# A change to a kernel

A Trainium2 kernel in raw Bass. Each change is traced through the code before it is run; then its result is given, and at the end why.

## The inputs

From the reference program:

~~~python
kernel_name = 'mk_recurrent_d1_jaxref_r4_9406a7'
_drawn_inputs = setup_inputs
def setup_inputs(seed: int=0):
    np.random.seed(seed)
    _w = jnp.asarray
    def _L0_attn_setup():
        import jax, jax.numpy as jnp
        import numpy as np
        import math
        EMBED_DIM = 256
        NUM_HEADS = 16
        HEAD_DIM = EMBED_DIM // NUM_HEADS
        key = jax.random.key(seed)
        ks = jax.random.split(key, 5)
        B, S, D = (2, 512, EMBED_DIM)
        s = 1.0 / math.sqrt(D)
        x = jax.random.normal(ks[0], (B, S, D), dtype=jnp.float32)
        W_qkv = jax.random.normal(ks[1], (3 * D, D), dtype=jnp.float32) * s
        b_qkv = jax.random.normal(ks[2], (3 * D,), dtype=jnp.float32) * 0.01
        W_out = jax.random.normal(ks[3], (D, D), dtype=jnp.float32) * s
        b_out = jax.random.normal(ks[4], (D,), dtype=jnp.float32) * 0.01
        return {'x': x, 'W_qkv': W_qkv, 'b_qkv': b_qkv, 'W_out': W_out, 'b_out': b_out}
    _L0_attn_in = _L0_attn_setup()
    def _L0_ffn_setup():
        import jax, jax.numpy as jnp
        import numpy as np
        B, S, H = (2, 1024, 256)
        I = 128
        E = 8
        TOPK = 2
        NGROUP = 2
        TOPK_GROUP = 1
        ROUTED_SCALE = 1.0
        def _silu(x):
            return x * jax.nn.sigmoid(x)
        key = jax.random.key(seed)
        ks = jax.random.split(key, 9)
        def w(k, shape, s=0.05):
            return jax.random.normal(k, shape, dtype=jnp.float32) * s
        return {'hidden_states': jax.random.normal(ks[0], (B, S, H), dtype=jnp.float32), 'router_weight': w(ks[1], (E, H)), 'correction_bias': w(ks[2], (E,)), 'w_gate': w(ks[3], (E, H, I)), 'w_up': w(ks[4], (E, H, I)), 'w_down': w(ks[5], (E, I, H)), 'sw_gate': w(ks[6], (H, I)), 'sw_up': w(ks[7], (H, I)), 'sw_down': w(ks[8], (I, H))}
    _L0_ffn_in = _L0_ffn_setup()
    _d = {'L0_attn_x': _L0_attn_in['x'], 'L0_attn_W_qkv': _L0_attn_in['W_qkv'], 'L0_attn_b_qkv': _L0_attn_in['b_qkv'], 'L0_attn_W_out': _L0_attn_in['W_out'], 'L0_attn_b_out': _L0_attn_in['b_out'], 'L0_ffn_router_weight': _L0_ffn_in['router_weight'], 'L0_ffn_correction_bias': _L0_ffn_in['correction_bias'], 'L0_ffn_w_gate': _L0_ffn_in['w_gate'], 'L0_ffn_w_up': _L0_ffn_in['w_up'], 'L0_ffn_w_down': _L0_ffn_in['w_down'], 'L0_ffn_sw_gate': _L0_ffn_in['sw_gate'], 'L0_ffn_sw_up': _L0_ffn_in['sw_up'], 'L0_ffn_sw_down': _L0_ffn_in['sw_down']}
    _x0 = _d['L0_attn_x']
    _d['L0_attn_x'] = jax.random.normal(jax.random.fold_in(jax.random.key(seed), 1), (4, 2048, 256), dtype=_x0.dtype)
    del _x0
    return _d
def setup_inputs(seed=0):
    import zlib
    import numpy as np
    out = dict(_drawn_inputs(seed))
    spreads = {}
    factors = {'L0_attn_b_qkv': 35.608,
     'L0_attn_b_out': 44.359,
     'L0_ffn_correction_bias': 14.972,
     'L0_ffn_router_weight': 3.602}
    for name, (base, spread) in spreads.items():
        noise = np.random.default_rng([zlib.crc32(name.encode()), seed]).standard_normal(out[name].shape)
        drawn = base * np.exp(spread * noise) if base else spread * noise
        out[name] = jnp.asarray(drawn.astype(out[name].dtype))
    for name, factor in factors.items():
        out[name] = (out[name] * factor).astype(out[name].dtype)
    return out
~~~

## The kernel

This version passes the check below. Parts that the changes do not touch are left out, as marked.

~~~python
import collections
import itertools
from contextlib import ExitStack
import numpy as np
import concourse.bass as bass
from concourse import mybir
ALU = mybir.AluOpType
ACT = mybir.ActivationFunctionType
AX = mybir.AxisListType
RMAX = bass.bass_isa.ReduceOp.max
F32 = mybir.dt.float32
BF16 = mybir.dt.bfloat16
F16 = mybir.dt.float16
U16 = mybir.dt.uint16
I32 = mybir.dt.int32
P = 128
B, S, D = 4, 2048, 256
H, HD = 16, 16
E, I = 8, 128
# ... lines 20 to 22 left out
TB = 512
NBLK = B * S // TB
BPB = S // TB
TT = TB // P
# ... lines 27 to 32 left out
ROWS = R0 + PAIRS * HD
# ... lines 34 to 38 left out
TILE_IN = 256
TILES_IN = 2 * B * S // TILE_IN + E
SLOTS_IN = TILES_IN * TILE_IN
WGU = 2 * DC * I
WROW = WGU + D
# ... lines 44 to 54 stand in the diff
VW = 32
EXPERTS = (E, *range(E))
LIFT = 32.0
LEAST_RECIP, MOST_RECIP = 2.0 ** -100, 2.0 ** 48
# ... lines 59 to 64 left out
HALF = 64
REACH = (128, 192, 256, 256, 320, 448, 576, 832, 1152, 1600)
UNDER = 32.0
SUMS = HD + 1
def bf16_parts(a):
    parts, rest = [], np.asarray(a, np.float32)
    for _ in range(3):
        part = (rest.view(np.uint32) & np.uint32(0xFFFF0000)).view(np.float32)
        parts.append(part)
        rest = (rest - part).astype(np.float32)
    return parts
def f16_parts(a):
    parts, rest = [], np.asarray(a, np.float32)
    for _ in range(3):
        part = rest.astype(np.float16)
        parts.append(part.astype(np.float32))
# ... lines 81 to 91 left out
    whole = lambda c: not diag - P < c < diag
# ... lines 93 to 111 left out
def plan():
    chunks, steps, at = [], [], {}
    for n in range(BH):
        limited = n % H < len(REACH)
        pairs = limited and 2 * REACH[n % H] + P <= TB
# ... lines 117 to 151 left out
def constants():
# ... lines 153 to 159 left out
        for n, part in enumerate(bf16_parts(slope[h:h + 1])):
# ... lines 161 to 164 left out
    side = np.ones((ROWS, 1), np.float32)
# ... lines 166 to 169 left out
    low = (np.arange(E)[None, :] < np.arange(E)[:, None]).astype(np.float32)
# ... lines 171 to 173 left out
        for n, part in enumerate(f16_parts(slope[h:h + 1] * np.float32(SLOPE_AT))):
# ... lines 175 to 180 left out
    turn = np.ones((P, 1), np.float32)
    turn[BIAS:BIAS + RB] = turn[HALF + BIAS:HALF + BIAS + RB] = -1.0
    head_sum = np.zeros((P, DC, VW), np.float32)
    head_sum[:, :, 0:H] = head_of
    limit = np.full((H, KT, KT), 2.0 ** 42, np.float32)
    tiles_off = np.abs(np.arange(KT)[:, None] - np.arange(KT)[None])
    for h, reach in enumerate(REACH):
# ... lines 188 to 190 left out
    return {
        "q_rows": as_bf16(q_rows).reshape(H * RS, S),
        "k_rows": as_bf16(k_rows).reshape(H * R0, S),
        "fold": (-2 * np.maximum(j[None] - k[:, None], 0)).astype(np.float32),
        "slopes": np.tile(slope[None], (P, 1)),
        "side": side,
        "head_of": head_of,
        "chosen": (np.arange(P) % VW == HD).astype(np.float32).reshape(P, 1),
        "lower": np.tile(low.reshape(1, E, E), (P, 1, 1)),
        "ident": np.eye(P, dtype=np.float32),
# ... lines 201 to 203 left out
        "turn": turn,
        "spread": as_bf16(np.tile(np.ascontiguousarray(np.transpose(head_of, (2, 1, 0))).reshape(1, H, DC * P), (3, 1, 1))).reshape(3 * H, DC * P),
        "head_sum": as_bf16(head_sum),
        "decay": decay,
# ... lines 208 to 214 stand in the diff
        "limit": (limit * np.float32(SCORE)).astype(np.float32),
    }
class Room:
    def __init__(self, nc, ctx, tag, keep):
        self.nc, self.ctx, self.tag, self.held = nc, ctx, tag, keep["held"]
    def sb(self, name, shape, dt=F32):
        return self.ctx.enter_context(self.nc.sbuf_tensor(f"{name}_{self.tag}", shape, dt))
    def ps(self, name, shape, dt=F32):
        return self.ctx.enter_context(self.nc.psum_tensor(f"{name}_{self.tag}", shape, dt))
# ... lines 224 to 227 left out
class Steps:
    def __init__(self, engine, sem, per):
        self.engine, self.sem, self.per = engine, sem, per
    def begin(self, turn):
        self.turn, self.k = turn, 0
    def __call__(self, ins):
        self.k += 1
        ins.then_inc(self.sem, 1)
        self.engine.wait_ge(self.sem, self.turn * self.per + self.k)
    def end(self):
        assert self.k == self.per, (self.k, self.per)
def tokens_stage(nc, a, keep):
    gate_all = keep["gate_all"]
    with ExitStack() as ctx:
# ... lines 242 to 359 left out
        with nc.Block() as block:
            @block.sync
            def _(sp):
                def load_x(j):
                    sp.dma_start(x_raw[:, j % 3], block_rows(x_rows, j)).then_inc(x_in[j % 3], 16)
                def store_parts(j, ks):
                    b, g = divmod(j, BPB)
                    cols = slice(g * TB, (g + 1) * TB)
                    for k in ks:
                        m = ORDER[k]
                        first = b * H + 8 * (m % DC)
                        dst = (q_stack if m < DC else k_stack)[first:first + 8, :, cols]
                        sp.wait_ge(part1, 4 * j + k + 1)
                        sp.wait_ge(part2, 4 * j + k + 1)
                        for n, part in enumerate((0, 0, 1) if m < DC else (0, 1, 0)):
                            sp.dma_start(dst[:, n * HD + 1:(n + 1) * HD + 1, :], parts[:, k, part, :]).then_inc(parts_out[k], 16)
# ... lines 376 to 393 left out
                def load_ahead(j):
# ... lines 395 to 401 left out
                    elif j == AHEAD + 1:
                        for dst, src in ((keep["turn"], a["turn"]), (keep["decay"], a["decay"])):
                            sp.dma_start(dst[:], src).then_inc(keep["consts_in"], 16)
# ... lines 405 to 409 left out
                with nc.allow_non_contiguous_dma(reason="512 biases, once"):
                    for group, sem in ((first_loads, raw_in), (loads, loaded)):
                        for dst, src in group:
                            sp.dma_start(dst, src).then_inc(sem, 16)
# ... lines 414 to 418 left out
                for j in range(NBLK):
# ... lines 420 to 425 left out
                    if j == 0:
                        for dst, src in expert_loads:
                            sp.dma_start(dst, src).then_inc(raw_e_in, 16)
# ... lines 429 to 445 left out
            def _(pe):
                def turn(j):
# ... lines 448 to 454 left out
                def chunks(j, ms):
# ... lines 456 to 503 left out
                def down(j):
# ... lines 505 to 547 left out
            def _(act):
                def high(n, dst, src):
                    nc.scalar.activation(dst, src, ACT.Copy, scale=scale[:, n:n + 1]).then_inc(w_high, 1)
                def size(dst, src):
                    nc.scalar.activation(dst, src, ACT.Abs).then_inc(sized, 1)
# ... lines 553 to 785 left out
def store_head(engine, keep, n, sems):
    par, width = n % 2, block_of(n)
    weighted = keep["weighted"].rearrange("(n r) s -> n r s", r=HD)
    dst = weighted[n].rearrange("r (j g c) -> r g j c", g=BPB, c=width)
    line = keep["sums"][n + H:n + H + 1, :].rearrange("o (j g c) -> o g j c", g=BPB, c=width)
    for g in range(BPB):
        rows = keep["out"][par][VW * g:VW * g + SUMS, :]
        engine.dma_start(dst[:, g], rows[0:HD].rearrange("r (j c) -> r j c", c=width)).then_inc(sems[par], 16)
        engine.dma_start(line[:, g], rows[HD:SUMS].rearrange("r (j c) -> r j c", c=width)).then_inc(sems[par], 16)
def store_inverse(engine, keep, b, sem):
    for n in range(3):
        dst = keep["turned"][(3 * b + n) * H:(3 * b + n + 1) * H, :].rearrange("h (e c) -> (h e) c", c=D)
        engine.dma_start(dst, keep["recip_parts"][:, n, :]).then_inc(sem, 16)
# ... lines 799 to 809 left out
    at = Steps(dve, keep["inverted"], 6)
# ... lines 811 to 822 left out
def store_constant(engine, a, keep, b, n, sem):
# ... lines 824 to 826 left out
    dst, src = ((q_stack[rows, BIAS:HALF, :], a["q_const"]), (k_stack[rows, BIAS:HALF, :], a["k_const"]), (k_stack[rows, 0, :], a["k_shift"]))[n]
    engine.dma_start(dst, src).then_inc(sem, 16)
def load_head(engine, keep, n):
    par = n % 2
    for dst, stack in ((keep["K"][par], keep["k_stack"]), (keep["Q"][par], keep["q_stack"])):
        rows = stack[n * HALF:(n + 1) * HALF, :]
        for half in range(2):
            engine.dma_start(dst[HALF * half:HALF * (half + 1), :], rows).then_inc(keep["stacks_in"][par], 16)
def load_v(engine, keep, n):
    par = n % 2
    b, h = divmod(n, H)
# ... lines 838 to 840 left out
def attend_stage(nc, a, keep):
    CHUNKS, STEPS, AT = plan()
    NC, NS = len(CHUNKS), len(STEPS)
    FOLDS = [0, *itertools.accumulate(len(c.folds) for c in CHUNKS)]
    FIRST_CHUNK = [min(i for i, c in enumerate(CHUNKS) if c.head == n) for n in range(BH)] + [NC]
    LAST_STEP = [max(i for i, s in enumerate(STEPS) if s.head == n) for n in range(BH)]
    READ_AT = [None, *(STEPS[CHUNKS[FIRST_CHUNK[n]].step].chunks[-1] for n in range(1, BH))]
    assert all(last % 2 == 1 for last in LAST_STEP)
    ENDS = [*itertools.accumulate(c.width for c in CHUNKS)]
    BATCH = ENDS[NC - 1] // B
    due = lambda first, gap, count, c: min(count, max(0, (ENDS[c] - first) // gap + 1))
# ... lines 852 to 854 left out
    for g in range(NS):
        alone = len(STEPS[g].chunks) == 1
        second = alone and g % 2 == 1 and len(STEPS[g - 1].chunks) == 1
# ... lines 858 to 861 left out
        halves_in[n] = [halves_in[n][0], g + 1] if second else [g + 1, halves_in[n][1]] if alone else [g + 1, g + 1]
    last_of = lambda c: STEPS[CHUNKS[c].step].chunks[-1]
    ROUTE_AT = [c for c in range(ROUTE_FROM, FIRST_CHUNK[H]) if (c % 2 == 0 if CHUNKS[c].head < 4 else CHUNKS[c].head > 6 or c == last_of(c))]
    PREFIX_AT = [ROUTE_AT[turn] for turn in PREFIX_TURNS]
# ... lines 866 to 883 stand in the diff
    GAPS = [st.chunks[0] for st in STEPS]
    LIST_AT = [next(c for c in GAPS if c >= LIST_FROM + GROUP * (g + 1) + 2) for g in range(GROUPS)]
    assert len(set(LIST_AT)) == GROUPS
    with ExitStack() as ctx:
        r = Room(nc, ctx, "att", keep)
        Q, V_raw, decay, turn, ident = (keep[n] for n in ("Q", "V_raw", "decay", "turn", "ident"))
# ... lines 890 to 895 left out
        limit = keep["o"][0:H, 3, 1, 0:KT * KT].rearrange("p (i k) -> p i k", k=KT)
        pair = keep["o"][0:H, 3, 1, KT * KT:KT * KT + 3 * B * KT].rearrange("p (n b t) -> p n b t", n=3, b=B)
        room, product, square = (keep["o"][0:H, n].rearrange("p c n -> p (c n)").rearrange("p (b i k) -> p b i k", b=B, k=KT) for n in range(3))
        within = keep["within"]
# ... lines 900 to 914 stand in the diff
        xs = early[:, 3 * WROW:3 * WROW + 4 * D].rearrange("p (n t d) -> p n t d", t=2, d=D)
        free = 3 * WROW + 4 * D
        xT = early[:, free:free + DC * TILE_IN].bitcast(F16).rearrange("p (s c n) -> p s c n", s=2, c=DC)
        hid = early[:, free + DC * TILE_IN:free + (DC + 1) * TILE_IN]
        ys = r.sb("ys", [P, 2, 2, D])
# ... lines 920 to 922 left out
        starts = r.sb("starts", [P, TILES_IN])
        lane = r.sb("lane", [P, 1])
        later = r.sb("later", [P, P], BF16)
        every = r.sb("every", [P, P], BF16)
        scratch = [keep["o"][:, u, c].rearrange("p (t e) -> p t e", e=E) for u in range(BPB) for c in range(DC)]
        rank, comb, slot, pick, same, *run = scratch[:7]
        score = keep["logits"][:]
        choice = xs.rearrange("p n t d -> p (n t d)")[:, 0:NT * E].rearrange("p (t e) -> p t e", e=E)
        duo = ys[:].rearrange("p n t d -> p (n t d)")[:, 0:NT * 12].rearrange("p (t k) -> p t k", k=6)
        beside = ys[:].rearrange("p n t d -> p (n t d)")[:, NT * 12:NT * 16]
        group = beside[:, 0:NT * 2]
        gmask = beside[:, NT * 2:NT * 4].rearrange("p (t k) -> p t k", k=2)
        beat = early[:, 0:3 * WROW].bitcast(BF16)[:, 0:NT * E * E].rearrange("p (t e f) -> p t e f", e=E, f=E)
        behind = early[:, free + TILES_IN * E:free + TILES_IN * E + 3 * NT]
        wsum = behind[:, 0:NT]
        spot = behind[:, NT:3 * NT].rearrange("p (n t) -> p n t", n=2)
        th = r.sb("th", [P, TILE_IN])
        chosen = th[:].bitcast(BF16).rearrange("p (t e) -> p t e", e=E)
        size = r.sb("size", [P, E])
        size_int = r.sb("size_int", [P, E], I32)
# ... lines 943 to 953 left out
        expd = r.sem("expd")
# ... lines 955 to 964 left out
        spotted, listed, order_step, order_ready = r.sem("spotted"), r.sem("listed"), r.sem("order_step"), r.sem("order_ready")
# ... lines 966 to 970 left out
        ys_out = [r.sem(f"ys_out{n}") for n in range(2)]
        mix_in = [r.sem(f"mix_in{n}") for n in range(PAIRS_AHEAD)]
        half_mixed, mixed = r.sem("half_mixed"), r.sem("mixed")
# ... lines 974 to 976 left out
        per_token = lambda t: t.unsqueeze(1).broadcast_to([P, NT, E])
        per_choice = lambda t: t.unsqueeze(2).broadcast_to([P, NT, E])
        route_loads = [(limit, a["limit"]), (lower[:], a["lower"]), (starts[:], a["starts"]), (lane[:], a["lane"]), (lanes[:], a["lanes"]),
                       (places[:], a["places"]), (tile_of[:], a["tile_of"]),
                       (later[:].bitcast(U16), a["later"]), (every[:].bitcast(U16), a["every"]),
                       (b_c[:], a["correction_bias"].rearrange("(o n) -> o n", o=1).broadcast_to([P, E]))]
        q_rows = keep["q_stack"].rearrange("(n r) s -> n r s", r=HALF)
# ... lines 984 to 990 stand in the diff
            @block.sync
            def _(sp):
                def load_sums(b):
# ... lines 994 to 1001 left out
                for dst, src in route_loads:
                    sp.dma_start(dst, src).then_inc(route_loaded, 16)
# ... lines 1004 to 1007 left out
                for n in range(BH):
                    b, h = divmod(n, H)
# ... lines 1010 to 1033 left out
                sp.wait_ge(mixed, NT)
# ... lines 1035 to 1039 left out
            def _(pool):
                index = lambda ap: bass.IndirectOffsetOnAxis(ap=ap, axis=0)
                def load_tile(i):
                    if i > 2:
                        pool.wait_ge(ff_down, i - 2)
                    nc.gpsimd.indirect_dma_start(w[:, i % 3, :], None, keep["w_rows"], index(keep["owner"][:, i:i + 1])).then_inc(w_in[i % 3], 16)
                    if i > 1:
                        pool.wait_ge(ff_turned, i - 1)
                    for t in range(2):
# ... lines 1049 to 1063 stand in the diff
                load_tile(1)
                for i in range(TILES_IN):
                    if i + 2 < TILES_IN:
# ... lines 1067 to 1075 stand in the diff
                    chunk = CHUNKS[c]
                    n, par = chunk.head, chunk.head % 2
                    if c == FIRST_CHUNK[n]:
                        pe.wait_ge(stacks_in[par], 64 * (n // 2 + 1))
                        pe.wait_ge(k_turned, n + 1)
                    if c >= SLOTS:
                        pe.wait_ge(expd, c + 1 - SLOTS)
                    todo = [[(off + x0 - q0, k, x0, x1, side) for x0, x1, side in pieces(n % H, q0, q1, k)] for _, off, k, q0, q1 in chunk.runs]
                    for turn in itertools.zip_longest(*todo):
                        for bank, piece in enumerate(turn):
                            if piece is None:
                                continue
                            off, k, x0, x1, side = piece
                            rows = slice(HALF * bank, HALF * bank + (BIAS if side is None else HALF))
                            at = bank * TB + off
                            mm = pe.matmul(SC[:, c % SLOTS, at:at + x1 - x0], K[par][side or 0][rows, k * P:(k + 1) * P],
                                           Q[par][rows, x0:x1], start=True, stop=True)
                    mm.then_inc(scored, 1)
                def weighted_sum(s):
                    step = STEPS[s]
# ... lines 1096 to 1100 left out
                    pe.wait_ge(expd, step.chunks[-1] + 1)
                    pe.wait_ge(faded, FOLDS[step.chunks[-1] + 1])
# ... lines 1103 to 1149 left out
                def down(i):
# ... lines 1151 to 1179 left out
            def _(act):
                def gate_tanh(i):
# ... lines 1182 to 1184 left out
                    nc.scalar.activation(th[:], F[:, 0:TILE_IN], ACT.Tanh, scale=halve[:, 0:1]).then_inc(ff_tanh, 1)
                for c, chunk in enumerate(CHUNKS):
                    act.wait_ge(scored, c + 1)
                    home, side = PLACE[chunk.step]
# ... lines 1189 to 1191 left out
                    nc.scalar.activation(probs[home][:, side + chunk.base:side + chunk.base + chunk.width],
                                         SC[:, c % SLOTS, start:start + chunk.width], ACT.Exp, scale=1 / SCORE).then_inc(expd, 1)
# ... lines 1194 to 1196 left out
            def _(dve):
# ... lines 1198 to 1200 left out
                def turn_k(n):
                    dve.wait_ge(stacks_in[n % 2], 64 * (n // 2 + 1))
                    v.tensor_scalar(K[n % 2][1][:], K[n % 2][0][:], turn[:], None, ALU.mult).then_inc(k_turned, 1)
# ... lines 1204 to 1206 left out
                def fade(c):
                    chunk = CHUNKS[c]
                    dve.wait_ge(expd, c + 1)
                    home, side = PLACE[chunk.step]
                    for _, _, k in chunk.folds:
                        at = side + AT[chunk.head, k] + k * P - window(chunk.head, k)[0]
# ... lines 1213 to 1235 left out
                def take_order():
                    dve.wait_ge(listed, GROUPS)
                    v.tensor_copy(in_tile, F[:, 0:2 * TILES_IN]).then_inc(order_step, 1)
                    dve.wait_ge(order_step, 1)
# ... lines 1240 to 1246 stand in the diff
                    if i > 0:
                        dve.wait_ge(ff_down, i)
                    v.scalar_tensor_tensor(out=hid[:], in0=th[:], scalar=1.0, in1=F[:, 0:TILE_IN],
                                           op0=ALU.add, op1=ALU.mult).then_inc(ff_half, 1)
                    dve.wait_ge(ff_half, i + 1)
                    v.scalar_tensor_tensor(out=hid[:], in0=F[:, TILE_IN:2 * TILE_IN], scalar=halve[:, 1:2], in1=hid[:],
                                           op0=ALU.mult, op1=ALU.mult).then_inc(ff_hid, 1)
# ... lines 1254 to 1268 stand in the diff
                    of_query = lambda n: pair[:, n].unsqueeze(3).broadcast_to(wide)
                    of_key = lambda n: pair[:, n].unsqueeze(2).broadcast_to(wide)
                    dve.wait_ge(peaks_in, 48)
# ... lines 1272 to 1287 left out
                def route():
# ... lines 1289 to 1321 left out
                    v.tensor_scalar(chosen[:], rank, 1.5, None, ALU.is_lt).then_inc(marked, 1)
# ... lines 1323 to 1337 left out
                    while d < NT:
                        v.tensor_copy(run[1 - par][:, 0:d, :], run[par][:, 0:d, :])
                        at(v.tensor_tensor(run[1 - par][:, d:NT, :], run[par][:, d:NT, :], run[par][:, 0:NT - d, :], ALU.add))
                        yield
                        par, d = 1 - par, 2 * d
                    at(v.tensor_scalar(size[:], run[par][:, NT - 1, :], TILE_IN - 1.0, None, ALU.add))
                    at(v.tensor_copy(size_int[:], size[:]))
                    at(v.tensor_scalar(size_int[:], size_int[:], -TILE_IN, None, ALU.bitwise_and))
# ... lines 1346 to 1359 left out
                    yield
                    at(v.tensor_reduce(spot[:, 0, :], pick, AX.X, ALU.min))
                    yield
                    at(v.scalar_tensor_tensor(out=pick, in0=rank, scalar=1.5, in1=slot, op0=ALU.is_lt, op1=ALU.mult))
# ... lines 1364 to 1372 stand in the diff
                    yield
                    at(v.tensor_tensor(past, starts[:].unsqueeze(2).broadcast_to([P, TILES_IN, E]),
                                       end[:].unsqueeze(1).broadcast_to([P, TILES_IN, E]), ALU.is_ge))
                    yield
                    at(v.tensor_reduce(expert[:], past, AX.X, ALU.add))
                    yield
                    at(v.tensor_scalar(expert[:], expert[:], E - 1.0, float(P), ALU.min, ALU.mult))
                    at(v.tensor_scalar(expert[:], expert[:], lane[:], None, ALU.add))
                    v.tensor_copy(keep["owner"][:], expert[:]).then_inc(routed, 1)
                    yield
                    for n in range(2):
                        at(v.tensor_tensor(same, slot, per_choice(spot[:, n, :]), ALU.is_equal))
# ... lines 1385 to 1387 left out
                        at(v.tensor_reduce(keep["share"][:, n, :], same, AX.X, ALU.add))
                        yield
                    at.end()
                def listing():
                    for g in range(GROUPS):
                        if g > 1:
                            dve.wait_ge(listed, g - 1)
                        for k in range(GROUP):
                            t, n = divmod(GROUP * g + k, 2)
                            mark = marks[:, g % 2, k]
# ... lines 1398 to 1404 stand in the diff
                dve.wait_ge(consts_in, 32)
                turn_k(0)
                for n in range(2):
                    ins = v.memset(V[n][:], 1.0)
# ... lines 1409 to 1419 left out
                for n in range(BH):
                    b, h = divmod(n, H)
                    chunks = range(FIRST_CHUNK[n], FIRST_CHUNK[n + 1])
                    half = len(chunks) // 2
                    for i, c in enumerate(chunks):
                        if CHUNKS[c].folds:
                            fade(c)
                        if c in ROUTE_AT:
                            next(routing, None)
                        if c >= LIST_FROM:
                            next(marking, None)
# ... lines 1431 to 1451 left out
def deliver_stage(nc, a, keep, out_dram):
# ... lines 1453 to 1457 left out
    with ExitStack() as ctx:
# ... lines 1459 to 1481 left out
        with nc.Block() as block:
# ... lines 1483 to 1508 left out
            def _(act):
                def gate(j):
# ... lines 1511 to 1613 left out
def general_tokens_stage(nc, a, keep):
    x_all, gate_all = keep["x_all"], keep["gate_all"]
    with ExitStack() as ctx:
# ... lines 1617 to 1742 left out
        with nc.Block() as block:
            @block.sync
            def _(sp):
                def load_x(j):
                    sp.dma_start(x_all[:, bass.ds(j * TT, TT), :], x_rows[bass.ds(j * TB, TB), :].rearrange("(t p) d -> p t d", p=P)).then_inc(x_in, 16)
                def store_parts(b, g):
                    j = b * BPB + g
                    for k, m in enumerate(ORDER):
                        dst = (q_parts if m < DC else k_parts)[bass.ds(b * H + 8 * (m % DC), 8), :, :, g * TB:(g + 1) * TB]
# ... lines 1752 to 1754 left out
                        for n in range(3):
                            sp.dma_start(dst[:, n], parts[:, k % 2, n, :]).then_inc(parts_out[k % 2], 16)
# ... lines 1757 to 1764 left out
                with nc.allow_non_contiguous_dma(reason="512 biases, once"):
                    for group, sem in ((first_loads, raw_in), (gu_loads[:4], raw_gu_in[0]), (gu_loads[4:], raw_gu_in[1]), (loads, loaded)):
                        for dst, src in group:
                            sp.dma_start(dst, src).then_inc(sem, 16)
# ... lines 1769 to 1783 left out
            def _(pe):
# ... lines 1785 to 1794 left out
                def down(j, e):
# ... lines 1796 to 1804 left out
                def turn(j):
# ... lines 1806 to 1812 left out
                def chunks(par, ms):
# ... lines 1814 to 1895 left out
            def _(act):
                def high(n, dst, src):
                    nc.scalar.activation(dst, src, ACT.Copy, scale=scale[:, n:n + 1]).then_inc(w_high, 1)
                def size(dst, src):
                    nc.scalar.activation(dst, src, ACT.Abs).then_inc(sized, 1)
# ... lines 1901 to 1962 left out
            def _(dve):
# ... lines 1964 to 1984 left out
                def tile_of(j, t):
# ... lines 1986 to 2032 left out
                def weigh(j, e):
                    dve.wait_ge(down_mm, NE * j + e + 1 + 1)
                    dve.wait_ge(added, NE * j + e)
                    for t in range(TT):
                        x = EXPERTS[e]
                        acc = gate_all[:, bass.ds(j * TT + t, 1), :].rearrange("p o d -> p (o d)")
# ... lines 2039 to 2117 left out
                for c in range(DC):
                    dve.wait_ge(w_high, 2 + c + 1)
                    low = w_gu[:, 1, c].rearrange("p w e i -> p (w e i)")
                    high = w_gu[:, 0, c].rearrange("p w e i -> p (w e i)")
# ... lines 2122 to 2135 left out
def general_load_stacks(engine, a, keep, n, Q, K, sem, shifted=True):
# ... lines 2137 to 2142 left out
    at = R0
    for part in range(3):
# ... lines 2145 to 2150 left out
def general_attention_stage(nc, a, keep, tag):
    SLOT, BACK = ring_slots()
    with ExitStack() as ctx:
        r = Room(nc, ctx, tag, keep)
        Q = [r.sb(f"Q{n}", [ROWS, S], BF16) for n in range(2)]
# ... lines 2156 to 2162 left out
        side = r.sb("side", [ROWS, 1])
# ... lines 2164 to 2179 left out
        expd = r.sem("expd")
# ... lines 2181 to 2189 left out
        with nc.Block() as block:
            @block.sync
            def _(sp):
# ... lines 2193 to 2203 left out
                for dst, src in ((side[:], a["side"]), (fold[:], a["fold"]), (slopes[:], a["slopes"]), (chosen[:], a["chosen"])):
                    sp.dma_start(dst, src).then_inc(loaded, 16)
# ... lines 2206 to 2220 left out
            def _(pool):
                def stage_v(turn, par):
                    pool.wait_ge(v_loaded[par], 16 * (turn + 1))
# ... lines 2224 to 2235 left out
            def _(pe):
                def scores(n, turn, par, t):
                    kt, half = t // 2, t % 2
                    if t == 0:
                        pe.wait_ge(stacks_in[par], LOADS * (turn + 1))
                        pe.wait_ge(k_turned, n + 1)
                    pe.wait_ge(expd, TILES * n + t - BACK[par * TILES + t] + 1 + RING)
# ... lines 2243 to 2248 left out
                def weighted_sum(n, par, kt):
# ... lines 2250 to 2252 left out
                    pe.wait_ge(expd, TILES * n + 2 * kt + 2 + RING)
# ... lines 2254 to 2282 left out
            def _(act):
                act.sem_inc(expd, RING)
                act.sem_inc(pv, DEPTH)
                act.sem_inc(out_ready, 2)
                with act.Fori(0, BH // 2) as i:
                    for par in range(2):
                        n = 2 * i + par
                        for t in range(TILES):
# ... lines 2291 to 2297 left out
                            nc.scalar.activation(probs[kt % DEPTH][:, half * 2 * TB:(half + 1) * 2 * TB],
                                                 SC[:, SLOT[par * TILES + t]].rearrange("p a b -> p (a b)"), ACT.Exp).then_inc(expd, 1)
            @block.vector
            def _(dve):
                v = nc.vector
                def turn_k(n, turn, par):
                    dve.wait_ge(stacks_in[par], LOADS * (turn + 1))
                    v.tensor_scalar(K[par][1][:], K[par][0][:], side[:], None, ALU.mult).then_inc(k_turned, 1)
# ... lines 2306 to 2312 left out
                def read_out(n, turn, par):
                    dve.wait_ge(pv, KT * (n + 1) + DEPTH)
                    dve.wait_ge(o_out[par], 16 * turn + 16)
# ... lines 2316 to 2372 left out
def general_maximum_stage(nc, a, keep):
    with ExitStack() as ctx:
        r = Room(nc, ctx, "max", keep)
        Q = r.sb("Q", [ROWS, S], BF16)
# ... lines 2377 to 2379 left out
        side = r.sb("side", [ROWS, 1])
# ... lines 2381 to 2391 left out
        with nc.Block() as block:
# ... lines 2393 to 2396 left out
            def _(act):
                for dst, src in ((fold[:], a["fold"]), (slopes[:], a["slopes"]), (side[:], a["side"]), (ident[:], a["ident"])):
                    act.dma_start(dst, src).then_inc(loaded, 16)
# ... lines 2400 to 2428 left out
            def _(dve):
# ... lines 2430 to 2434 left out
                with dve.Fori(0, BH) as n:
                    steps.begin(n)
                    dve.wait_ge(stacks_in, (LOADS - 16) * (n + 1))
                    v.tensor_scalar(K[1][:], K[0][:], side[:], None, ALU.mult).then_inc(k_turned, 1)
# ... lines 2439 to 2523 left out
def build(nc, a, out):
    with ExitStack() as ctx:
        scratch = lambda name, shape, dt: nc.dram_tensor(name, shape, dt).ap()
        hold = lambda name, shape, dt=F32: ctx.enter_context(nc.sbuf_tensor(name, shape, dt))
        keep = {
            "held": [],
# ... lines 2530 to 2536 stand in the diff
            "sums": scratch("sums", ((B + 1) * H, S), F32),
            "turned": scratch("turned", (B * 3 * H, S), BF16),
            "weighted": scratch("weighted", (BH * HD, S), F32),
            "stats": scratch("stats", (3 * VW, NBLK * TT), F32),
            "q_parts": scratch("q_parts", (BH * 3 * HD, S), BF16),
            "k_parts": scratch("k_parts", (BH * 3 * HD, S), BF16),
            "values": scratch("values", (BH * P, KT * HD), F32),
            "shifts": scratch("shifts", (BH * RC, S), BF16),
            "heads": scratch("heads", (BH * P, TB), F32),
            "recips": scratch("recips", (BH * BPB, TB), F32),
        }
        with ExitStack() as fast:
            pass_on = lambda name, shape, dt=F32: fast.enter_context(nc.sbuf_tensor(name, shape, dt))
            keep |= {
                "stat": pass_on("stat", [P, NBLK, TT]),
# ... lines 2552 to 2558 stand in the diff
                "decay": pass_on("decay", [P, H, P]),
                "turn": pass_on("turn", [P, 1]),
                "ident": pass_on("ident", [P, P]),
                "owner": pass_on("owner", [P, TILES_IN], I32),
                "o": pass_on("o", [P, BPB, DC, TB]),
                "x": pass_on("x", [P, BPB, TT, D]),
                "w_o": pass_on("w_o", [P, DC, D]),
                "inverse": pass_on("inverse", [P, 2, S], BF16),
                "spread": pass_on("spread", [3 * H, DC, P], BF16),
                "out": [pass_on(f"out{n}", [P, TB]) for n in range(2)],
                "sums_in": pass_on("sums_in", [P, D]),
                "recip": pass_on("recip", [P, D]),
                "recip_parts": pass_on("recip_parts", [P, 3, D], BF16),
                "least": pass_on("least", [P, D]),
                "most": pass_on("most", [P, D]),
                "within": pass_on("within", [H, 1]),
# ... lines 2575 to 2620 left out
~~~

## The check

Each version is built for the chip and then run in the instruction-level simulator with its race detector on. The run must end, and the outputs must be finite and agree with the reference within bounds. A version can fail by a data race, a semaphore race, a deadlock, NaN or inf, wrong values, a read of memory that it has not written, or a refusal by the build. The simulator fills memory that was never written with NaN and refuses most reads of bytes that still belong to an earlier tile. The race detector takes semaphore waits and drains, with what follows from them, as order. Queue order serves between TensorE's matmuls and transposes, except in the row-tile case below; on another engine it does not order a compute instruction's write after an earlier compute instruction's read, whatever the distance. It also counts as data races, when nothing orders them, two engines on one PSUM bank and 32-partition quadrant, reads included; two matmuls from different row tiles of one tiling mode into one bank and quadrant; and two Pool instructions in which different Q7 cores both read or both write the same 16 partitions, the cores being counted from each operand's start partition. A wait on an engine's compute instruction covers its earlier compute instructions. Most reads of SBUF or PSUM bytes last written under another tensor's name are refused, padding included.

## Change 1, to the kernel above

~~~diff
--- before.py
+++ after.py
@@ -44,11 +44,13 @@
 GROUP = 4
 ROUTE_FROM, SIDE_FROM = 8, 8
 PREFIX_TURNS, LIST_TURN, LISTED_AFTER, TILES_AFTER = (31, 36), 61, 136, 16
-FF_SIDES = (("turn", 0, 4), ("gate", 1, 1), ("down", 0, 5))
+FF_SIDES = (("turn", 0, 4), ("gate", 1, 1), ("down", 0, 4))
+FF_EACH = 14500
 FF_PARTS = {"turn": ("turn", 0), "take": ("turn", 1), "gate": ("gate", 0), "up": ("gate", 0), "tanh": ("gate", 3), "hid": ("gate", 4),
             "down": ("down", 0), "y": ("down", 1)}
-MIX_FROM, MIX_TO = 326, 393
-PAIRS_AHEAD = 8
+MIX_FROM, MIX_TO = 361, 395
+PAIRS_AHEAD = 2
+PADDING = P
 BIAS = 1 + 3 * HD
 STEEP = 3
 XS = 2.0 ** 11
@@ -208,7 +210,7 @@
         "starts": np.tile(np.arange(TILES_IN, dtype=np.float32)[None] * TILE_IN, (P, 1)),
         "lanes": np.tile(np.arange(P, dtype=np.float16)[None], (P, 1)),
         "places": np.tile(np.arange(2 * TILES_IN, dtype=np.float16)[None], (P, 1)),
-        "tile_of": np.tile(np.arange(NBLK * TT, dtype=np.float32)[None], (P, 1)),
+        "tile_of": np.tile(PADDING / P + np.arange(2 * NBLK * TT, dtype=np.float32)[None], (P, 1)),
         "lane": np.arange(P, dtype=np.float32).reshape(P, 1),
         "later": as_bf16(np.triu(np.ones((P, P), np.float32), 1) - 1),
         "every": as_bf16(np.ones((P, P), np.float32)),
@@ -866,18 +868,22 @@
     LIST_FROM = ROUTE_AT[LIST_TURN]
     ORDER_AT = LIST_FROM + LISTED_AFTER
     FF_AT, ready = [], ENDS[ORDER_AT + TILES_AFTER - 1]
+    ff_first = ready
     for i in range(TILES_IN):
         FF_AT.append({})
         for part, side, apart in FF_SIDES:
-            ready = next(ENDS[st.chunks[0]] for s, st in enumerate(STEPS) if s % 2 == side and ENDS[st.chunks[0]] >= ready + apart * 1000)
+            ready += apart * 1000
+            if part == "turn":
+                ready = max(ready, ff_first + i * FF_EACH)
+            ready = next(ENDS[st.chunks[0]] for s, st in enumerate(STEPS) if s % 2 == side and ENDS[st.chunks[0]] >= ready)
             FF_AT[i][part] = ENDS.index(ready)
     FF_TILES = {part: {FF_AT[i][where] + later: i for i in range(TILES_IN)} for part, (where, later) in FF_PARTS.items()}
-    assert 100 * ENDS[FF_AT[-1]["down"] + 1] < (MIX_FROM - PAIRS_AHEAD) * BATCH
+    assert 100 * ENDS[FF_AT[-1]["down"] + 1] < (MIX_FROM - 4) * BATCH
     MIX_FIRST, MIX_GAP = MIX_FROM * BATCH // 100, (MIX_TO - MIX_FROM) * BATCH // 100 // (NBLK * TT)
     ff_due = lambda part, c: [FF_TILES[part][c]] if c in FF_TILES[part] else []
     mix_due = lambda c: fresh(MIX_FIRST, MIX_GAP, NBLK * TT, c)
     chunk_at = lambda columns: next(c for c, end in enumerate(ENDS) if end >= columns) + 1
-    fetch_at = lambda t, n: chunk_at(MIX_FIRST + (t - PAIRS_AHEAD) * MIX_GAP + n * MIX_GAP // 2)
+    fetch_at = lambda j, n: chunk_at(MIX_FIRST + (TT * (j - PAIRS_AHEAD) + TT // 2 * n) * MIX_GAP)
     gate_all = keep["gate_all"]
     NT = NBLK * TT
     GROUPS = 2 * NT // GROUP
@@ -900,15 +906,16 @@
         SC = r.ps("SC", [P, SLOTS, 2 * TB])
         O = r.ps("O", [P, TB])
         row_of = r.sb("row_of", [P, 2, TILES_IN], I32)
+        back_of = r.sb("back_of", [P, 2, TILES_IN], I32)
         halve = r.sb("halve", [P, 2])
         early = keep["x"][:].rearrange("p u t d -> p (u t d)")
-        fetched = early[:, 0:2 * PAIRS_AHEAD * D].rearrange("p (n k d) -> p n k d", k=2, d=D)
+        pairs = early[:, 0:2 * PAIRS_AHEAD * TT * D].rearrange("p (n k t d) -> p n k t d", k=2, t=TT, d=D)
         lanes = r.sb("lanes", [P, P], F16)
         places = r.sb("places", [P, 2 * TILES_IN], F16)
-        tile_of = r.sb("tile_of", [P, NT])
-        high_int = r.sb("high_int", [P, 2, NT], I32)
+        tile_of = r.sb("tile_of", [P, 2 * NT])
         high = r.sb("high", [P, 2, NT])
         low = r.sb("low", [P, 2, NT])
+        high_int = low[:].bitcast(I32)
         marks = early[:, 0:2 * GROUP * 208].bitcast(F16).rearrange("p (g k n) -> p g k n", g=2, k=GROUP)
         in_tile, listed_rows = (early[:, 2 * GROUP * 208 + n * 2 * TILES_IN:2 * GROUP * 208 + (n + 1) * 2 * TILES_IN] for n in range(2))
         w = early[:, 0:3 * WROW].rearrange("p (n k) -> p n k", k=WROW)
@@ -984,7 +991,7 @@
         k_rows = keep["k_stack"].rearrange("(n r) s -> n r s", r=HALF)
         weighted = keep["weighted"].rearrange("(n r) s -> n r s", r=HD)
         v_rows = keep["values"].rearrange("(j p q) k -> j p (q k)", p=P, q=TT)
-        pairs = fetched
+        returned = keep["ys"][PADDING:PADDING + 2 * NBLK * TB, :].rearrange("(n j t p) d -> n j p t d", n=2, t=TT, p=P)
         PRODUCTS = [(c, wp, xp) for c in range(DC) for wp, xp in ((0, 0), (0, 1), (1, 0))]
         w_of = lambda i, part, c, n: w[:, i % 3, 0:WGU].bitcast(F16)[:, ((part * DC + c) * 2 + n) * I:((part * DC + c) * 2 + n + 1) * I]
         with nc.Block() as block:
@@ -1049,15 +1056,14 @@
                         nc.gpsimd.indirect_dma_start(xs[:, i % 2, t, :], None, keep["xn"], index(row_of[:, t, i:i + 1])).then_inc(xs_in[i % 2], 16)
                 def store_tile(i):
                     pool.wait_ge(ff_y, i + 1)
-                    dst = keep["ys"][i * TILE_IN:(i + 1) * TILE_IN, :].rearrange("(t p) d -> p t d", p=P)
-                    pool.dma_start(dst, ys[:, i % 2]).then_inc(ys_out[i % 2], 16)
-                def fetch(t):
-                    if t >= PAIRS_AHEAD:
-                        pool.wait_ge(mixed, t - PAIRS_AHEAD + 1)
+                    for t in range(2):
+                        nc.gpsimd.indirect_dma_start(keep["ys"], index(back_of[:, t, i:i + 1]), ys[:, i % 2, t, :], None).then_inc(ys_out[i % 2], 16)
+                def fetch(j):
+                    if j >= PAIRS_AHEAD:
+                        pool.wait_ge(mixed, TT * (j - PAIRS_AHEAD + 1))
                     for n in range(2):
-                        pool.wait_ge(expd, fetch_at(t, n))
-                        nc.gpsimd.indirect_dma_start(pairs[:, t % PAIRS_AHEAD, n, :], None, keep["ys"],
-                                                     index(keep["place"][:, n, t:t + 1])).then_inc(mix_in[t % PAIRS_AHEAD], 16)
+                        pool.wait_ge(expd, fetch_at(j, n))
+                        pool.dma_start(pairs[:, j % PAIRS_AHEAD, n], returned[n, j]).then_inc(mix_in[j % PAIRS_AHEAD], 16)
                 pool.wait_ge(routed, 1)
                 pool.wait_ge(order_ready, 1)
                 load_tile(0)
@@ -1067,9 +1073,9 @@
                         load_tile(i + 2)
                     store_tile(i)
                 for n in range(2):
-                    pool.wait_ge(ys_out[n], 16 * (TILES_IN // 2))
-                for t in range(NBLK * TT):
-                    fetch(t)
+                    pool.wait_ge(ys_out[n], 32 * (TILES_IN // 2))
+                for j in range(NBLK):
+                    fetch(j)
             @block.tensor
             def _(pe):
                 def scores(c):
@@ -1240,7 +1246,13 @@
                     v.scalar_tensor_tensor(out=listed_rows, in0=F[:, 2 * TILES_IN:4 * TILES_IN], scalar=float(P), in1=in_tile,
                                            op0=ALU.mult, op1=ALU.add).then_inc(order_step, 1)
                     dve.wait_ge(order_step, 2)
-                    v.tensor_copy(row_of[:].rearrange("p t i -> p i t"), listed_rows.rearrange("p (i t) -> p i t", t=2)).then_inc(order_ready, 1)
+                    v.tensor_copy(back_of[:].rearrange("p t i -> p i t"), listed_rows.rearrange("p (i t) -> p i t", t=2)).then_inc(order_step, 1)
+                    dve.wait_ge(order_step, 3)
+                    v.tensor_scalar(listed_rows, listed_rows, -float(PADDING), None, ALU.add).then_inc(order_step, 1)
+                    dve.wait_ge(order_step, 4)
+                    v.tensor_copy(row_of[:].rearrange("p t i -> p i t"), listed_rows.rearrange("p (i t) -> p i t", t=2)).then_inc(order_step, 1)
+                    dve.wait_ge(order_step, 5)
+                    v.tensor_scalar(row_of[:], row_of[:], NBLK * TB - 1, None, ALU.bitwise_and).then_inc(order_ready, 1)
                 def gated(i):
                     dve.wait_ge(ff_tanh, i + 1)
                     dve.wait_ge(ff_gu, 2 * i + 2)
@@ -1254,15 +1266,17 @@
                 def take_y(i):
                     dve.wait_ge(ff_down, i + 1)
                     if i > 1:
-                        dve.wait_ge(ys_out[i % 2], 16 * (i // 2))
+                        dve.wait_ge(ys_out[i % 2], 32 * (i // 2))
                     v.tensor_copy(ys[:, i % 2].rearrange("p t d -> p (t d)"), F[:]).then_inc(ff_y, 1)
                 def mix(t):
-                    dve.wait_ge(mix_in[t % PAIRS_AHEAD], 32 * (t // PAIRS_AHEAD + 1))
+                    j, k = divmod(t, TT)
+                    if k == 0:
+                        dve.wait_ge(mix_in[j % PAIRS_AHEAD], 32 * (j // PAIRS_AHEAD + 1))
                     acc = gate_all[:, t, :]
                     for n, sem in enumerate((half_mixed, mixed)):
                         if n:
                             dve.wait_ge(half_mixed, t + 1)
-                        v.scalar_tensor_tensor(out=acc, in0=pairs[:, t % PAIRS_AHEAD, n, :], scalar=keep["share"][:, n, t:t + 1], in1=acc,
+                        v.scalar_tensor_tensor(out=acc, in0=pairs[:, j % PAIRS_AHEAD, n, k, :], scalar=keep["share"][:, n, t:t + 1], in1=acc,
                                                op0=ALU.mult, op1=ALU.add).then_inc(sem, 1)
                 def guard():
                     wide = [H, B, KT, KT]
@@ -1364,9 +1378,9 @@
                     yield
                     at(v.tensor_reduce(spot[:, 1, :], pick, AX.X, ALU.max))
                     yield
-                    at(v.tensor_copy(keep["place"][:], spot[:]))
-                    at(v.tensor_scalar(high_int[:], keep["place"][:], -P, None, ALU.bitwise_and))
-                    at(v.tensor_copy(high[:], high_int[:]))
+                    at(v.tensor_copy(high_int, spot[:]))
+                    at(v.tensor_scalar(high_int, high_int, -P, None, ALU.bitwise_and))
+                    at(v.tensor_copy(high[:], high_int))
                     yield
                     at(v.tensor_tensor(low[:], spot[:], high[:], ALU.subtract))
                     at(v.tensor_scalar(high[:], high[:], 1.0 / P, None, ALU.mult))
@@ -1398,7 +1412,7 @@
                             v.tensor_scalar(mark[:, 0:P], lanes[:], low[:, n, t:t + 1], None, ALU.is_equal)
                             v.tensor_scalar(mark[:, P:P + 2 * TILES_IN], places[:], high[:, n, t:t + 1], lane[:], ALU.is_equal, ALU.mult)
                             ins = v.tensor_scalar(mark[:, P + 2 * TILES_IN:P + 4 * TILES_IN], places[:], high[:, n, t:t + 1],
-                                                  tile_of[:, t:t + 1], ALU.is_equal, ALU.mult)
+                                                  tile_of[:, n * NT + t:n * NT + t + 1], ALU.is_equal, ALU.mult)
                             if k == GROUP - 1:
                                 ins.then_inc(spotted, 1)
                             yield
@@ -2530,7 +2544,7 @@
             "gate_all": hold("gate_all", [P, NBLK * TT, D]),
             "redo": hold("redo", [1, 1], I32),
             "xn": scratch("xn", (B * S, D), F32),
-            "ys": scratch("ys", (SLOTS_IN, D), F32),
+            "ys": scratch("ys", (PADDING + 2 * NBLK * TB, D), F32),
             "w_rows": scratch("w_rows", (E * P, WROW), F32),
             "q_stack": scratch("q_stack", (BH * HALF, S), F16),
             "k_stack": scratch("k_stack", (BH * HALF, S), F16),
@@ -2552,7 +2566,6 @@
                 "undo": pass_on("undo", [P, 4]),
                 "logits": pass_on("logits", [P, NBLK * TT, E]),
                 "share": pass_on("share", [P, 2, NBLK * TT]),
-                "place": pass_on("place", [P, 2, NBLK * TT], I32),
                 "Q": [pass_on(f"Q{n}", [P, S], F16) for n in range(2)],
                 "K": [pass_on(f"K{n}", [P, S], F16) for n in range(2)],
                 "V_raw": [pass_on(f"V_raw{n}", [P, KT, HD]) for n in range(2)],
~~~

### Trace

1. The hunks, in order.
- Constants: `down` gap 5→4, `FF_EACH`, mix window 361 to 395, `PAIRS_AHEAD` 2, `PADDING` 128.
- `tile_of`: 128 columns holding 1..128.
- `FF_AT`: paced by `FF_EACH`; assert changed; `fetch_at` per block.
- New `back_of`; `pairs` reshaped; `high_int` aliases `low`.
- `returned`: view of `ys` rows 128 onward.
- `store_tile`: two indirect scatters on `ys_out`; `fetch`: plain DMAs on `mix_in`; final waits doubled.
- `take_order`: three new instructions, `order_step` 3 to 5.
- `take_y`, `mix`: new counts and indices.
- `route`: `place` replaced by `high_int`.
- `listing`: column `n*NT+t` of `tile_of`.
- `build`: `ys` reshaped, `place` removed.

2. Numbers. NBLK = 16, TT = 4, NT = 64, TILES_IN = 16384/256 + 8 = 72, SLOTS_IN = 18432. `ys` now has 128 + 16384 = 16512 rows.

3. SBUF space, bytes per partition. Added: `back_of` 576, `tile_of` +256. Removed: `high_int` 512, `place` 512. Net −192. `pairs` takes 2·2·4·256 = 4096 floats of `early`, as did 2·8·256; `x` holds 4096. It fits exactly.

4. Asserts. Does the last `down` stay below 3.57·BATCH? The pace gives at least `ff_first` + 71·14500 = `ff_first` + 1,029,500 columns. BATCH comes from `plan()`, which is left out, so this sum cannot be formed. In the old code the gaps summed to at least 10000 per tile under a bound of 3.18·BATCH.

5. `high_int` over `low`. The sequence is `at(copy(high_int, spot))`, `at(and)`, `at(copy(high, high_int))`, then `at(subtract into low)`. Each `at` increments and waits, so the write of `low` follows the last read of `high_int`. The bytes keep the name `low`. The number of `at` calls is three before and after, so `at.end()` still balances. Slot 300 gives high_int 256, low 44, high 2.

6. Listed rows. For a filled slot, F's second half holds `tile_of[n*64+t]` = 1 + 64n + t and `in_tile` holds the lane p. So `listed_rows` = 128 + 8192n + 128t + p.
- n=0, t=0, p=0: 128, first row of `returned`.
- n=1, t=3, p=5: 128 + 8192 + 384 + 5 = 8709.
- n=1, t=63, p=127: 128 + 8192 + 8064 + 127 = 16511, the last row.
`returned` splits rows as n·8192 + j·512 + t·128 + p, which matches with t = 4j + k. Values up to 128 are exact in F16, the dtype of `marks`. Each token has two choices, so all 16384 rows receive one write and no fetched row is left unwritten.

7. `row_of`. After subtracting 128: 8192n + token; the mask 8191 leaves the token (8581 & 8191 = 389 = 3·128 + 5). For an empty slot no mark matches, `listed_rows` is 0, the shifted value is −128, and −128 & 8191 = 8064, inside the 8192 rows of `xn`. The int32 `bitwise_and` on VectorE, in place, has the form of the `size_int` line. The chain is ordered: copy to `back_of` (step 3), wait, overwrite `listed_rows` (4), wait, copy (5), wait, mask, `order_ready`. Pool waits `order_ready` 1, which covers `back_of` as an earlier instruction of the same engine.

8. Empty slots in the scatter. Do they collide? 18432 slots against 16384 choices leave 2048 empty slots on any input. In `take_order` the lines computing `listed_rows` from `F` and `in_tile` carry no lane term for an empty slot, so `back_of` is 0 for all of them; rows 1 to 127 of the padding are never used. Line 1240 onward is printed in the diff and lines 1236 to 1239 are printed, so no line between the copy of `in_tile` and `back_of` spreads them. The listing matmul on TensorE is left out; its operands are the one-hot `mark[:, 0:P]` and two products that are zero off the match. Every empty slot therefore writes `ys` row 0.

9. Within one DMA. The Trainium skill, "DMA: Bandwidth & Descriptors", states that destination indices of a scatter must be unique in one DMA, and that a repeated row keeps one writer's data. Row 0 is repeated up to 128 times. It is never read, since `returned` starts at row 128, so values are not harmed.

10. Between DMAs. `store_tile(i)` waits `ff_y` ≥ i+1 once and issues t=0 and t=1 back to back, with no wait on `ys_out` between them. The same page states that two DMAs through the same queue are not ordered and that only the completion semaphore orders them.
- Expert sizes are rounded up to 256, so the total is at most 16384 + 8·255 = 18424 < 18432. Being a multiple of 256, it is at most 71 tiles.
- Tile 71 is therefore wholly empty on every input. Both of its scatters, t=0 and t=1, write row 0 from all 128 partitions.
- Any expert's last tile with more than 128 empty slots does the same earlier.
Two unordered writes to the same DRAM bytes follow.

11. Across tiles. `store_tile(i)` follows `take_y(i)`, which waits `ys_out[i%2]` ≥ 32·(i//2), the completion of tile i−2. Tile i−1 counts on the other semaphore. `load_tile(i+2)` waits `ff_down` ≥ i and `ff_turned` ≥ i+1; neither implies that store i−1 has landed, because `take_y(i+1)` comes later. Tiles 70 and 71 thus also overlap on row 0 when tile 70 has an empty slot. Moreover the destination operand is the whole of `keep["ys"]`; a detector that takes the operand's full range would report already at tile 0. The Trainium skill does not say how that range is counted, and the finding of step 10 does not depend on it.

12. `ys_out` counts. Each tile adds 32. `take_y(2)` waits 32, `take_y(37)` waits 576 (tiles 1..35, 18 tiles), `take_y(71)` waits 1120. At each wait only tile i−2's two DMAs can be in flight on that semaphore and the full sum is demanded. The final wait is 32·36 = 1152, the total per parity. These agree.

13. `fetch` and `mix`. `fetch(0)`, `fetch(1)` follow the final `ys_out` waits, which through `ff_y` and `ff_down` also free `w` and `xs` in `early`. `fetch(2)` waits `mixed` ≥ 4, the end of block 0; `fetch(15)` waits 56, the end of block 13. `mix(0)` waits `mix_in[0]` ≥ 32, `mix(28)` (j=7) waits `mix_in[1]` ≥ 128, `mix(60)` waits 256, the total of 8 fetches. For k > 0 the earlier wait on VectorE still holds. `fetch_at(j, n)` lies 8 or 6 gaps before `mix(4j)` is due, so the `expd` value it needs is reached earlier and no cycle forms. Both sides have shape [128, 4, 256].

14. Weighing. Space, counts, aliasing and index arithmetic close. The assert of step 4 cannot be evaluated from the printed lines. The fault that is certain on every input is the pair of scatters in `store_tile` writing `ys` row 0 with nothing between them, at tile 71 at the latest. The outputs would be right, but the race detector is expected to report the write-write overlap in DRAM. A pass would need the detector to overlook indirect destinations. The forecast is a data race.

Verdict before the run: it fails with a data race (chance of passing: 36 in 100).

### Result

The version failed with a data race.

~~~text
RaceCondition: Single-core race (core 0)
WRITE(ys) without proper synchronization with prior op WRITE(ys) that updates ys_out0_att to 496, but this WRITE only waited on ys_out0_att >= 480. Both are SDMA packets (numbered per (queue, engine) ring, over the whole run, in the order their producers registered them): prior is packets on SWDGE queue 0 (qPoolDynamic) engines 3,4,5,6,7,8,9,10,11,12,13,14,15 (#159 on engine 0); current is packets on SWDGE queue 0 (qPoolDynamic) engines 0,1,2,3,4,5,6,7,8,9,10,11,12,13,14,15 (#160 on engine 0): the two DMAs spray these bytes over their engines differently (or the simulator does not know which e [cut]
Prior Instruction I-5845 :  PL DMACopy out=[dt.float32@ys_set:[[256, 16512], [1, 256]]] in=[dt.float32@ys_att_set:[[1024, 128], [1, 256]], dt.int32@back_of_att_set+30:[[144, 128], [1, 1]], R[Pool_last_index_5843]] queue=qPoolDynamic mode=Copy oob_is_err=True cce_op=AluOpType.bypass single_packet=False ant_dge_precooked=False  update:S[ys_out0_att]+=16
Current Instruction I-5848 :  PL DMACopy out=[dt.float32@ys_set:[[256, 16512], [1, 256]]] in=[dt.float32@ys_att_set+256:[[1024, 128], [1, 256]], dt.int32@back_of_att_set+102:[[144, 128], [1, 1]], R[Pool_last_index_5846]] queue=qPoolDynamic mode=Copy oob_is_err=True cce_op=AluOpType.bypass single_packet=False ant_dge_precooked=False  update:S[ys_out0_att]+=16
~~~

## Trying a fix

Step 10 found this. `back_of` +30 and +102 (72 + 30) are tile 30's t=0 and t=1 scatters; 480 = 32·15 precedes them, 496 completes only t=0. Both write row 0. A repair must give empty slots separate rows, curing steps 9 and 11 too.

~~~diff
--- before.py
+++ after.py
@@ -51,5 +51,5 @@
 MIX_FROM, MIX_TO = 361, 395
 PAIRS_AHEAD = 2
-PADDING = P
+PADDING = SLOTS_IN
 BIAS = 1 + 3 * HD
 STEEP = 3
@@ -1247,10 +1247,15 @@
                                            op0=ALU.mult, op1=ALU.add).then_inc(order_step, 1)
                     dve.wait_ge(order_step, 2)
+                    v.tensor_scalar(in_tile, places[:], float(P), None, ALU.mult).then_inc(order_step, 1)
+                    dve.wait_ge(order_step, 3)
+                    v.scalar_tensor_tensor(out=listed_rows, in0=in_tile, scalar=lane[:], in1=listed_rows,
+                                           op0=ALU.add, op1=ALU.max).then_inc(order_step, 1)
+                    dve.wait_ge(order_step, 4)
                     v.tensor_copy(back_of[:].rearrange("p t i -> p i t"), listed_rows.rearrange("p (i t) -> p i t", t=2)).then_inc(order_step, 1)
-                    dve.wait_ge(order_step, 3)
+                    dve.wait_ge(order_step, 5)
                     v.tensor_scalar(listed_rows, listed_rows, -float(PADDING), None, ALU.add).then_inc(order_step, 1)
-                    dve.wait_ge(order_step, 4)
+                    dve.wait_ge(order_step, 6)
                     v.tensor_copy(row_of[:].rearrange("p t i -> p i t"), listed_rows.rearrange("p (i t) -> p i t", t=2)).then_inc(order_step, 1)
-                    dve.wait_ge(order_step, 5)
+                    dve.wait_ge(order_step, 7)
                     v.tensor_scalar(row_of[:], row_of[:], NBLK * TB - 1, None, ALU.bitwise_and).then_inc(order_ready, 1)
                 def gated(i):
~~~

Column c, lane p gets spare row 128c + p, at most 18431; filled slots start at 18432, so the maximum leaves them unchanged. All 18432 destinations differ. Tile numbers reach 271, exact in F16, and masked empty rows stay inside `xn`. No SBUF tile is added; DRAM `ys` grows to 34816 rows. `order_step` reaches 7 in sequence. A second race in `fetch`, or wrong values hidden so far, remains the main risk; a pass is more likely. Chance of passing: 80 in 100.

The patched version passed the check.

The pass confirms that distinct rows end the race; it proves no hunk alone, and the patched version was not run on a chip. The patch cures the fault for the check, leaving a tile's two scatters in flight together but enlarging `ys`. "Both write row 0" rests on the left-out listing matmul. "A repair must give empty slots separate rows" is too strong for the reported race: waits on `ys_out` could order the scatters, though the repeats of step 9 would stay.

## Why change 1 failed

The deciding rule is in the Trainium skill, "DMA: Bandwidth & Descriptors": a later DMA's write is ordered after an earlier DMA's write by the completion semaphore, not by a shared queue. Before the change each tile went out as one plain DMA into its own 256 rows of `ys`, empty slots included, so no two stores shared a destination.

On a chip, row 0 is never read, since `returned` starts at 128, so outputs would stand whichever write lands last (not run).

On a chip. Only the checker objects to this; by the code and the pages no harm to the result on a chip follows (not run).

The trace in hindsight. Steps 8 and 10 decided it. The pair came ahead of tile 71, likely the case of an expert's partly filled last tile that step 10 also named. Step 8 rested partly on the left-out listing matmul, step 4 on the left-out `plan()`. The result settles step 4: the build accepted the assert. It settles step 11's doubt: no report came at tile 0, and the patched version scatters with the whole of `ys` as its operand and passes, so the detector goes by indexed rows. The repeats of step 9 and the cross-tile overlap of step 11 are absent from the patched version.

To carry over. When a plain store becomes an indirect scatter, work out the index that empty or padding slots receive, and check that no destination row repeats within one DMA or across DMAs with no completion wait between them.
